# A change to a kernel

A Trainium2 kernel in raw Bass. Each change is traced through the code before it is run; then its result is given, and at the end why.

## The inputs

From the reference program:

~~~python
kernel_name = 'mk_hybrid_d1_jaxref_r8_17b80a'
~~~

The reference program's inputs, by name, type and shape:

~~~text
L0_attn_a_x: float32 [8, 256, 128]
L0_attn_a_norm_w: float32 [128]
L0_attn_a_norm_b: float32 [128]
L0_attn_a_W_in: float32 [512, 128]
L0_attn_a_conv_w: float32 [256, 4]
L0_attn_a_conv_b: float32 [256]
L0_attn_a_W_dt: float32 [256, 256]
L0_attn_a_b_dt: float32 [256]
L0_attn_a_W_B: float32 [16, 256]
L0_attn_a_W_C: float32 [16, 256]
L0_attn_a_D: float32 [256]
L0_attn_a_A_log: float32 [256, 16]
L0_attn_a_W_out: float32 [128, 256]
L0_attn_b_W_attn: float32 [128, 384]
L0_attn_b_b_attn: float32 [384]
L0_attn_b_W_proj: float32 [128, 128]
L0_attn_b_b_proj: float32 [128]
L0_ffn_Wr1: float32 [128, 32]
L0_ffn_br1: float32 [32]
L0_ffn_Wr2: float32 [32, 8]
L0_ffn_br2: float32 [8]
L0_ffn_Ws1: float32 [128, 512]
L0_ffn_bs1: float32 [512]
L0_ffn_Ws2: float32 [512, 128]
L0_ffn_bs2: float32 [128]
L0_ffn_We1: float32 [8, 128, 512]
L0_ffn_be1: float32 [8, 512]
L0_ffn_We2: float32 [8, 512, 128]
L0_ffn_be2: float32 [8, 128]
~~~

## The kernel

This version passes the check below. Parts that the changes do not touch are left out, as marked.

~~~python
from contextlib import ExitStack
import math
import concourse.bass as bass
from concourse import mybir
P = 128
F32 = mybir.dt.float32
BF16 = mybir.dt.bfloat16
U32 = mybir.dt.uint32
ALU = mybir.AluOpType
ACT = mybir.ActivationFunctionType
AX_X = mybir.AxisListType.X
def hybrid_block_kernel(nc, t, out):
    B, S, C = t["L0_attn_a_x"].shape
    T = B * S
    NT = T // P
    NCH, CT = 4, NT // 4
    CW = CT * P
    BPC = CW // S
    DI, NS = t["L0_attn_a_A_log"].shape
    KC = t["L0_attn_a_conv_w"].shape[1]
    NE, _, FI = t["L0_ffn_We1"].shape
    NI = FI // P
    RH = t["L0_ffn_Wr1"].shape[1]
    NH, HD = 16, C // 16
    NG, GH = 4, 4
    QT = S // P
    EPS = 1e-5
    assert C == P and DI == 2 * P and BPC == 2 and QT == 2 and NG * GH == NH
    with ExitStack() as ctx:
        def sb(name, shape, dt=F32):
            return ctx.enter_context(nc.sbuf_tensor(name, shape, dt))
        def sem(name):
            return ctx.enter_context(nc.semaphore(name))
        bank = [ctx.enter_context(nc.psum_tensor(f"bank{i}", [P, 512], F32)) for i in range(8)]
        X = sb("X", [P, NT, C])
        D = sb("D", [P, NT, C])
        U = sb("U", [P, NT, C])
# ... lines 38 to 40 left out
        ident = sb("ident", [P, P])
# ... lines 42 to 44 left out
        stage = sb("stage", [P, 2, CT, C])
        xnT = sb("xnT", [P, 2, CW])
# ... lines 47 to 49 left out
        st_r = sb("st_r", [P, NT])
# ... lines 51 to 81 left out
        NB, UB = -(-((2 * T + NE * (P - 1)) // P) // 4) * 4, 4
# ... lines 83 to 113 left out
        more = w_nat[:, 768:896].rearrange("p (e n) -> p e n", e=NE)
# ... lines 115 to 140 left out
        wat = sb("wat", [P, 3 * C])
        ra = arena[:, 8192:8320].rearrange("p (h i) -> p h i", h=2 * NH)
        rb = arena[:, 8320:8448].rearrange("p (h i) -> p h i", h=2 * NH)
        wqk = sb("wqk", [P, 2 * NH, 32])
        bat = arena[0:1, 9888:9888 + 2 * C]
        rope = arena[:, 10144:10400].rearrange("p (q h i) -> p q h i", q=2, h=2 * NH)
        bra = arena[0:1, 8448:8576].rearrange("p (h i) -> p h i", h=2 * NH)
        brb = arena[0:1, 8576:8704].rearrange("p (h i) -> p h i", h=2 * NH)
# ... lines 149 to 152 left out
        bqk = sb("bqk", [P, 2 * NG])
        bv = sb("bv", [P, C])
        bpj = sb("bpj", [P, C])
        wpj = sb("wpj", [P, C])
        qblk = arena[:, 0:8192].rearrange("p (s g j t) -> p s g j t", s=2, g=NG, j=GH)
        PR = arena[:, 8192:8192 + 3072].rearrange("p (s n) -> p s n", s=2)
        PT = arena[:, 11264:11264 + 3072].rearrange("p (s n) -> p s n", s=2)
        kT = arena[:, 14336:16384].rearrange("p (s g t) -> p s g t", s=2, g=NG)
        va = U[:].rearrange("p n c -> p (n c)").rearrange("p (s q h d) -> p s q h d", s=2, q=QT, h=NH)
        ngm = sb("ngm", [P, 2, QT, GH])
        conv_f = conv[:].rearrange("p s h t -> p (s h t)")
        oT = conv_f[:, 0:2 * S].rearrange("p (s t) -> p s t", s=2)
        rden = sb("rden", [P, 2, QT, GH])
        yat = conv_f[:, 2 * S:4 * S].rearrange("p (s q h d) -> p s q h d", s=2, q=QT, h=NH)
        yT = conv_f[:, 4 * S:6 * S].rearrange("p (s t) -> p s t", s=2)
        ld_x = sem("ld_x")
        ld_a = sem("ld_a")
        ld_f = sem("ld_f")
        ld_b = sem("ld_b")
        n_ld = {"x": 0, "a": 0, "f": 0, "b": 0}
        st_hole = sem("st_hole")
        st_zero = sem("st_zero")
        st_wbc = sem("st_wbc")
        st_tr = sem("st_tr")
        st_cp = sem("st_cp")
        st_const = sem("st_const")
        st_A = sem("st_A")
        st_rope = sem("st_rope")
# ... lines 181 to 187 stand in the diff
            return bass.ds(c * n, n)
        def bcast(ap, n):
            return ap.unsqueeze(ap.ndim).broadcast_to(list(ap.shape) + [n])
        act_steps = sem("act_steps")
        pool_steps = sem("pool_steps")
        def apart(engine, steps=act_steps):
            engine.sem_inc(steps, 1)
        LN = {k: {q: sem(f"{k}_{q}") for q in ("m", "c", "q", "v", "s", "r")} for k in ("ln0", "ln1", "lnf0", "lnb", "lnf1")}
        def ln_vector(v, k, src, dst):
            s = LN[k]
            nc.vector.tensor_reduce(st_sum[:], src, AX_X, ALU.add).then_inc(s["m"], 1)
            v.wait_ge(s["m"], 1)
            nc.vector.tensor_scalar(st_mean[:], st_sum[:], 1.0 / C, None, ALU.mult).then_inc(s["m"], 1)
            v.wait_ge(s["m"], 2)
            nc.vector.tensor_tensor(dst, src, bcast(st_mean[:], C), ALU.subtract).then_inc(s["c"], 1)
            v.wait_ge(s["q"], 1)
            nc.vector.tensor_reduce(st_sum[:], SQ[:].rearrange("p (n c) -> p n c", c=C), AX_X,
                                    ALU.add).then_inc(s["v"], 1)
            v.wait_ge(s["s"], 1)
            nc.vector.reciprocal(st_r[:], st_sd[:]).then_inc(s["r"], 1)
            v.wait_ge(s["r"], 1)
        def ln_scalar(a, k, src):
# ... lines 210 to 213 left out
            nc.scalar.activation(st_sd[:], st_sum[:], ACT.Sqrt, bias=eps_t[:, 0:1], scale=1.0 / C).then_inc(s["s"], 1)
        eps_t = sb("eps_t", [P, 1])
        one_t = sb("one_t", [P, 1])
        m1_st, m1_tr, m1_xn, m1_xz, m1_xe, m1_ze, m1_cd, m1_cv, m1_xc = (
            sem("m1_" + q) for q in ("st", "tr", "xn", "xz", "xe", "ze", "cd", "cv", "xc"))
        m2_mm, m2_ab, m2_ex, m2_re, m2_hi, m2_r, m2_md, m2_st, m2_ln = (
            sem("m2_" + q) for q in ("mm", "ab", "ex", "re", "hi", "r", "md", "st", "ln"))
        m3_dt, m3_dx, m3_a, m3_bb, m3_cb, m3_cs, m3_b, m3_sc, m3_hc, m3_ns, m3_ya, m3_y, m3_o, m3_x = (
            sem("m3_" + q) for q in ("dt", "dx", "a", "bb", "cb", "cs", "b", "sc", "hc", "ns", "ya", "y", "o", "x"))
        FS = {q: sem(f"f_{q}") for q in (
            "st", "tr", "xt", "r1", "r1s", "lg", "g", "ge", "ga", "mk", "pf", "ix", "eb", "py", "pd", "sc",
            "l1", "h", "l2", "x", "ld0", "ld1", "ld2", "ld3", "bt", "bx", "wc", "b1", "bh", "b2", "by", "bd", "so0", "so1", "so2", "so3", "dn")}
# ... lines 226 to 233 stand in the diff
                    step(i, j)
            for j in range(UB):
                step(NB // UB - 1, j)
        def exists(i, j):
            return j < UB or not isinstance(i, int)
        XB, RB = (0, 1, 6, 7), (2, 3, 4, 2)
        def ffn_scalar(a, k, ln):
            f = FS
            ln_scalar(a, ln, D)
            for c in range(NCH):
                a.wait_ge(f["tr"], c + 1 + k * RUN["tr"])
                nc.scalar.activation(xT[:, cols(c)], bank[XB[c]][:], ACT.Copy).then_inc(f["xt"], 1)
            a.wait_ge(f["st"], NCH + k * RUN["st"])
            for q in range(2):
                nc.scalar.activation(pay[:, q, :, 0:C], D[:], ACT.Copy).then_inc(f["py"], 1)
            a.wait_ge(f["ge"], 1 + k * RUN["ge"])
            nc.scalar.activation(gex[:], gex[:], ACT.Exp).then_inc(f["ga"], 1)
            a.wait_ge(f["ge"], 2 + k * RUN["ge"])
            nc.scalar.activation(wk[:, 1, :], wk[:, 0, :], ACT.Exp, scale=1.0 / 2).then_inc(f["ga"], 1)
            with a.Fori(0, NCH // 2) as i:
                for s in range(2):
                    c = 2 * i + s
                    a.wait_ge(f["l2"], c + 1 + k * RUN["l2"])
                    for b in range(NI):
                        a.wait_ge(f["l1"], c * NI + b + 1 + k * RUN["l1"])
                        nc.scalar.activation(hsT[s][:, b, :], bank[b][:], ACT.Silu,
                                             bias=b1s[:, b:b + 1]).then_inc(f["h"], 1)
            def x_out(i, j):
                a.wait_ge(f["bt"], i * UB + j + 1 + UB + k * RUN["bt"])
                nc.scalar.activation(xbT[:, j % UB, :], bank[j % 2][:, 0:P], ACT.Copy).then_inc(f["bx"], 1)
            def hidden(i, j):
                a.wait_ge(f["wc"], i * UB + j + 1 + k * RUN["wc"])
                a.wait_ge(f["b1"], i * UB + j + 1 + k * RUN["b1"])
                for b in range(NI):
                    last = nc.scalar.activation(hbT[:, j % UB, b, :], bank[2 + j % 2][:, b * P:(b + 1) * P], ACT.Silu,
                                                bias=wst[j % UB][:, FI + b:FI + b + 1])
                last.then_inc(f["bh"], 1)
            def step(i, j):
                if exists(i, j + 2):
                    x_out(i, j + 2)
                if exists(i, j + 1):
                    hidden(i, j + 1)
            x_out(0, 0)
            x_out(0, 1)
            hidden(0, 0)
            each_block(a, step)
        def ffn_pool(p, k):
# ... lines 281 to 289 left out
            for n in range(NT):
                for q in range(2):
                    nc.gpsimd.indirect_dma_start(slots[k], bass.IndirectOffsetOnAxis(ap=slot[:, q, n:n + 1], axis=0),
                                                 pay[:, q, n, :], None).then_inc(f["sc"], 16)
            with p.Fori(0, NB // UB) as i:
# ... lines 295 to 301 left out
        def ffn_sync(sp, k):
            f = FS
            sp.wait_ge(f["sc"], 16 * 2 * NT + k * RUN["sc"])
            with sp.Fori(0, NB // UB) as i:
                for u in range(UB):
                    n = i * UB + u
                    sp.wait_ge(f["bt"], n + 1 + k * RUN["bt"])
                    sp.wait_ge(f["bd"], n + 1 + k * RUN["bd"])
                    sp.dma_start(xrow[:, u, :], slots[k][bass.ds(n * P, P), :]).then_inc(f[f"ld{u}"], 16)
            for u in range(UB):
                sp.wait_ge(f[f"so{u}"], 16 * (NB // UB) + 16 + k * RUN["so"])
            yv = results.rearrange("(q n p) c -> p q n c", q=2, p=P)
            for c in range(NCH):
                for q in range(2):
                    sp.dma_start(yin[:, q, c * CT:(c + 1) * CT, :],
                                 yv[:, q, c * CT:(c + 1) * CT, :]).then_inc(f[f"ld{c}"], 16)
        def ffn_vector(v, k, ln):
            f = FS
            ln_vector(v, ln, X[:], D[:])
            for c in range(NCH):
                nc.vector.tensor_tensor(D[:, c * CT:(c + 1) * CT, :], D[:, c * CT:(c + 1) * CT, :],
                                        bcast(st_r[:, c * CT:(c + 1) * CT], C), ALU.mult).then_inc(f["st"], 1)
# ... lines 324 to 413 left out
            def step(i, j):
                if exists(i, j + 1):
                    where(i, j + 1)
                result(i, j)
                if exists(i, j + UB - 1):
                    weights(i, j + UB - 1)
# ... lines 420 to 427 left out
            for c in range(NCH):
                v.wait_ge(f[f"ld{c}"], (k + 1) * RUN["ld"])
                for q in range(2):
                    for n in range(c * CT, (c + 1) * CT):
                        if q:
                            v.wait_ge(f["dn"], n + c * CT + 1 + k * RUN["dn"])
                        nc.vector.scalar_tensor_tensor(out=X[:, n, :], in0=yin[:, q, n, :], scalar=wk[:, 3 - q, n:n + 1],
                                                       in1=X[:, n, :], op0=ALU.mult, op1=ALU.add).then_inc(f["dn"], 1)
            v.wait_ge(f["dn"], 2 * NT + k * RUN["dn"])
            assert g[0] == (k + 1) * RUN["g"]
        def ffn_tensor(pe, k):
            f = FS
            for c in range(NCH):
                pe.wait_ge(f["st"], c + 1 + k * RUN["st"])
                for n in range(CT):
                    last = nc.tensor.transpose(bank[XB[c]][:, n * P:(n + 1) * P], D[:, c * CT + n, :], ident[:])
                last.then_inc(f["tr"], 1)
# ... lines 445 to 469 left out
            def shared2(c):
                pe.wait_ge(f["h"], c * NI + NI + NI + k * RUN["h"])
                pe.wait_ge(f["x"], c + 1 + k * RUN["x"])
                for n in range(CT):
# ... lines 474 to 488 left out
            def turn(i, j):
                pe.wait_ge(f[f"ld{j % UB}"], 16 * (i + j // UB + 1) + k * RUN["ld"])
                pe.wait_ge(f["bx"], i * UB + j + 1 + k * RUN["bx"])
                nc.tensor.transpose(bank[j % 2][:, 0:P], xrow[:, j % UB, 0:C], ident[:]).then_inc(f["bt"], 1)
# ... lines 493 to 508 left out
                                            start=(b == 0), stop=(b == NI - 1))
                last.then_inc(f["b2"], 1)
            def step(i, j):
                if exists(i, j + 2):
                    turn(i, j + 2)
                if exists(i, j + 1):
                    layer1(i, j + 1)
                layer2(i, j)
            turn(0, 0)
# ... lines 518 to 530 stand in the diff
        def probsT(g, kt):
# ... lines 532 to 591 stand in the diff
                nc.vector.reciprocal(rden[:, g % 2, :, :], o[:, :, :, HD]).then_inc(f["rd"], 1)
# ... lines 593 to 664 stand in the diff
                        last = nc.tensor.matmul(bank[6][32 * j:32 * j + 32, kt * P:S], va[:, s, kt, GH * g + j, :],
                                                probsT(g, kt)[:, j, :], start=(kt == 0), stop=(kt == QT - 1),
                                                tile_position=(0, 32 * j), skip_group_check=True)
# ... lines 668 to 735 stand in the diff
            xv = t["L0_attn_a_x"].rearrange("b (q p) c -> p (b q) c", p=P)
            for c in range(NCH):
                sp.dma_start(X[:, c * CT:(c + 1) * CT, :], xv[:, c * CT:(c + 1) * CT, :]).then_inc(ld_x, 16)
            def load(key, s, dst, src, **how):
                sp.dma_start(dst, src, **how).then_inc(s, 16)
                n_ld[key] += 16
            def rows(v):
                return v.rearrange("(a n) -> a n", a=1)
            def column(dst, v, h=1):
                load("a", ld_a, dst, v.rearrange("(h p) -> p h", h=h), allow_slow_non_contiguous=True)
            load("a", ld_a, ident[:], t["c_ident"])
# ... lines 747 to 757 left out
            sp.wait_ge(st_wbc, 1)
# ... lines 759 to 761 left out
            load("b", ld_b, wat[:], t["L0_attn_b_W_attn"])
            load("b", ld_b, rope, t["c_rope"].partition_broadcast(P))
            load("b", ld_b, bat, rows(t["L0_attn_b_b_attn"])[:, 0:2 * C])
            load("b", ld_b, bv[:], t["L0_attn_b_b_attn"][2 * C:3 * C].partition_broadcast(P))
            load("b", ld_b, bpj[:], t["L0_attn_b_b_proj"].partition_broadcast(P))
            load("b", ld_b, wpj[:], t["L0_attn_b_W_proj"])
# ... lines 768 to 780 left out
            load("f", ld_f, br1[:], t["L0_ffn_br1"].rearrange("(p a) -> p a", a=1))
            load("f", ld_f, br2[:], t["L0_ffn_br2"].partition_broadcast(P))
            load("f", ld_f, iota[:], t["c_iota"].partition_broadcast(P))
            load("f", ld_f, iotaP[:], t["c_iotaP"].partition_broadcast(P))
            load("f", ld_f, fresh[:], t["c_fresh"].partition_broadcast(P))
            load("f", ld_f, dest[:], t["c_dest"])
            load("f", ld_f, tri[:], t["c_tri"])
            ffn_sync(sp, 0)
            ffn_sync(sp, 1)
# ... lines 790 to 797 stand in the diff
            pool.sem_inc(m3_hc, 4)
            nc.gpsimd.memset(hole[:, 0:C], 0.0).then_inc(st_hole, 1)
            nc.gpsimd.memset(hole[:, C:SW], float(4 * T)).then_inc(st_hole, 1)
            pool.wait_ge(st_hole, 2)
            half = NB // 2
            for u in range(UB):
                nc.gpsimd.dma_start(slots[u // 2].rearrange("(n p) w -> p n w", p=P)[:, u % 2 * half:(u % 2 + 1) * half, :],
                                    hole[:].unsqueeze(1).broadcast_to([P, half, SW])).then_inc(FS[f"so{u}"], 16)
            nc.gpsimd.memset(wbc_n, 0.0).then_inc(st_wbc, 1)
# ... lines 807 to 811 left out
            nc.gpsimd.memset(wqk[:], 0.0).then_inc(st_zero, 1)
# ... lines 813 to 816 left out
            nc.gpsimd.tensor_copy(identb[:], ident[:]).then_inc(st_const, 1)
            nc.gpsimd.tensor_copy(sel[:], sel_f).then_inc(st_const, 1)
            pool.wait_ge(ld_b, LOADED_B)
            nc.gpsimd.tensor_copy(cmask[:].rearrange("p (j k) -> p j k", k=P),
                                  cmask_f.unsqueeze(1).broadcast_to([P, 512 // P, P])).then_inc(st_const, 1)
            pool.wait_ge(ld_b, LOADED_B)
            n = 0
            for w, wa, wb, o in ((wat[:, 0:2 * C], ra, rb, wqk[:, :, 0:HD]),
                                 (bat, bra, brb, bqk_r[:, :, 0:HD])):
                p = w.shape[0]
                pair = w.rearrange("p (h i two) -> p h i two", h=2 * NH, two=2)
                turned = o.rearrange("p h (i two) -> p h i two", two=2)
                cos, sin = rope[0:p, 0, :, :], rope[0:p, 1, :, :]
                for first, second, op in ((0, 1, ALU.subtract), (1, 0, ALU.add)):
                    nc.gpsimd.tensor_tensor(wa, pair[:, :, :, first], cos, ALU.mult).then_inc(st_rope, 1)
                    nc.gpsimd.tensor_tensor(wb, pair[:, :, :, second], sin, ALU.mult).then_inc(st_rope, 1)
                    n += 2
                    pool.wait_ge(st_rope, n)
                    nc.gpsimd.tensor_tensor(turned[:, :, :, first], wa, wb, op).then_inc(st_rope, 1)
                    n += 1
                    pool.wait_ge(st_rope, n)
            with pool.Fori(0, NCH) as c:
                for n in range(NS):
                    pool.wait_ge(m3_cs, c * NS + n + 1 + 2)
                    for h in range(2):
                        k = 2 * n + h
                        pool.wait_ge(m3_sc, c * 2 * NS + k + 1 + NR)
                        nc.gpsimd.tensor_tensor(hst[:, k % NR, :], hst[:, k % NR, :], Csb[:, n % 2, :],
                                                ALU.mult).then_inc(m3_hc, 1)
            pool.wait_ge(m3_x, 2 * NCH)
            nc.gpsimd.memset(arena[:, 0:8192], 0.0).then_inc(st_qz, 1)
            nc.gpsimd.memset(va, 0.0).then_inc(st_qz, 1)
            pool.wait_ge(st_qz, 2)
            nc.gpsimd.memset(va[:, :, :, :, HD:HD + 1], 1.0).then_inc(st_qz, 1)
            ffn_pool(pool, 0)
            ffn_pool(pool, 1)
        @block.scalar
        def _(act):
            act.sem_inc(m1_xe, 4)
            act.sem_inc(m1_ze, 2)
            act.sem_inc(m1_xc, 4)
            act.sem_inc(m2_ab, 4)
            act.sem_inc(m2_hi, 2)
            act.sem_inc(m3_cs, 2)
# ... lines 861 to 867 stand in the diff
            ln_scalar(act, "ln1", D)
            act.wait_ge(ld_a, LOADED_A)
            with act.Fori(0, NCH // 2) as i:
                for s in range(2):
                    c = 2 * i + s
                    act.wait_ge(m1_tr, c + 1 + 2)
                    nc.scalar.activation(xnT[:, s, :], bank[6 + s][:], ACT.Identity, bias=nb[:, 0:1],
                                         scale=nw[:, 0:1]).then_inc(m1_xn, 1)
                    act.wait_ge(m1_cv, 2 * c + 2)
                    for h in range(2):
                        act.wait_ge(m1_xz, 4 * c + h + 1)
                        nc.scalar.activation(xpad[:, s, h, :, KC - 1:KC - 1 + S],
                                             bank[2 * s + h][:].rearrange("p (b t) -> p b t", b=BPC),
                                             ACT.Copy).then_inc(m1_xe, 1)
# ... lines 882 to 891 left out
            nc.scalar.activation(Am[:], Am[:], ACT.Exp).then_inc(st_A, 1)
            with act.Fori(0, NCH // 2) as i:
                for s in range(2):
                    c = 2 * i + s
                    for h in range(2):
                        act.wait_ge(m2_mm, 3 * c + h + 1)
                        apart(act)
                        nc.scalar.activation(dt_[:, h, cols(c)], bank[2 * s + h][:], ACT.Abs,
                                             bias=bdt[:, h:h + 1]).then_inc(m2_ab, 1)
                    act.wait_ge(m2_mm, 3 * c + 3)
                    apart(act)
                    nc.scalar.activation(BCs[:, cols(c)], bank[4 + s][:], ACT.Copy).then_inc(m2_hi, 1)
                    for h in range(2):
                        act.wait_ge(m2_ab, 2 * c + h + 1 + 4)
                        apart(act)
                        nc.scalar.activation(dt_[:, h, cols(c)], dt_[:, h, cols(c)], ACT.Exp,
                                             scale=-1.0).then_inc(m2_ex, 1)
            act.wait_ge(m2_ex, 2 * NCH)
            for h in range(2):
                nc.scalar.activation(dt_[:, h, :], dt_[:, h, :], ACT.Ln, bias=one_t[:, 0:1]).then_inc(m2_ln, 1)
            with act.Fori(0, NCH) as c:
                act.wait_ge(st_A, 2)
                for n in range(NS):
                    act.wait_ge(m3_cb, c * NS + n + 1)
                    act.wait_ge(m3_hc, c * 2 * NS + 2 * n + 2)
                    nc.scalar.activation(Csb[:, n % 2, :], bank[2 + n % 2][:], ACT.Copy).then_inc(m3_cs, 1)
                    for h in range(2):
# ... lines 919 to 922 left out
                        nc.scalar.activation(decay[:, k % NR, :, 1:S],
                                             dt_[:, h, cols(c)].rearrange("p (b t) -> p b t", b=BPC)[:, :, 1:S],
                                             ACT.Exp, scale=Am[:, h, n:n + 1]).then_inc(m3_a, 1)
# ... lines 926 to 928 left out
        @block.vector
        def _(v):
            v.sem_inc(m1_cv, 4)
            v.sem_inc(m2_re, 4)
            v.sem_inc(m2_r, 2)
            v.sem_inc(m3_sc, NR)
            v.sem_inc(m3_b, 4)
            v.sem_inc(m3_ya, 2)
# ... lines 937 to 944 stand in the diff
            v.wait_ge(LN["ln0"]["r"], 2)
            ln_vector(v, "ln1", U[:], D[:])
            for n, dst in enumerate((winT[:].rearrange("p a b -> p (a b)"), wdtT[:].rearrange("p a b c -> p (a b c)"),
                                     wboT[:].rearrange("p a b -> p (a b)"))):
                v.wait_ge(st_tr, n + 1)
                nc.vector.tensor_copy(dst, bank[n][:, 0:dst.shape[1]]).then_inc(st_cp, 1)
            v.wait_ge(ld_a, LOADED_A)
            with v.Fori(0, NCH // 2) as i:
                for s in range(2):
                    c = 2 * i + s
                    v.wait_ge(m1_tr, c + 1)
                    nc.vector.tensor_tensor(stage[:, s, :, :], D[:, chunk(c), :], bcast(st_r[:, chunk(c)], C),
                                            ALU.mult).then_inc(m1_st, 1)
                for s in range(2):
                    c = 2 * i + s
                    for k in range(KC):
                        for h in range(2):
                            src = xpad[:, s, h, :, k:k + S]
                            dst = conv[:, s, h, :].rearrange("p (b t) -> p b t", b=BPC)
                            if k == 0:
                                v.wait_ge(m1_xe, 2 * c + h + 1 + 4)
                                v.wait_ge(m1_xc, 2 * c + h + 1)
                                nc.vector.tensor_scalar(dst, src, cw[:, h, 0:1], cb[:, h:h + 1], ALU.mult,
                                                        ALU.add).then_inc(m1_cd, 1)
                                continue
                            v.wait_ge(m1_cd, c * (2 * KC - 2) + 2 * k + h - 1)
                            last = nc.vector.scalar_tensor_tensor(out=dst, in0=src, scalar=cw[:, h, k:k + 1], in1=dst,
                                                                  op0=ALU.mult, op1=ALU.add)
# ... lines 973 to 978 left out
            nc.vector.tensor_copy(bqk[:], bank[6][:, 0:2 * NG]).then_inc(st_bqc, 1)
            v.wait_ge(st_A, 1)
            nc.vector.tensor_scalar(Am[:], Am[:], -1.0, None, ALU.mult).then_inc(st_A, 1)
            with v.Fori(0, NCH // 2) as i:
                for s in range(2):
                    c = 2 * i + s
                    for h in range(2):
                        v.wait_ge(m2_ab, 2 * c + h + 1 + 4)
                        nc.vector.tensor_scalar(dtx[:, h, cols(c)], bank[2 * s + h][:], bdt[:, h:h + 1], 0.0, ALU.add,
# ... lines 988 to 997 left out
            with v.Fori(0, NCH) as c:
                for h in range(2):
                    v.wait_ge(m2_ln, h + 1)
                    nc.vector.tensor_tensor(dt_[:, h, cols(c)], dt_[:, h, cols(c)], dtx[:, h, cols(c)], ALU.add)\
                        .then_inc(m3_dt, 1)
                for h in range(2):
                    v.wait_ge(m3_dt, 2 * c + h + 1)
                    nc.vector.tensor_tensor(dtx[:, h, cols(c)], dt_[:, h, cols(c)], xc[:, h, cols(c)], ALU.mult)\
# ... lines 1006 to 1015 left out
                for k in range(2 * NS):
# ... lines 1017 to 1021 left out
                    nc.vector.tensor_tensor_scan(hst[:, k % NR, :], decay[:, k % NR, :, :].rearrange("p b t -> p (b t)"),
                                                 inp[:, k % NR, :], 0.0, ALU.mult, ALU.add).then_inc(m3_sc, 1)
                for h in range(2):
                    v.wait_ge(m3_ns, c * 2 * NS + 2 * NS - 1 + h + NR)
                    nc.vector.scalar_tensor_tensor(out=ybuf[:, h, :], in0=xc[:, h, cols(c)], scalar=Dv[:, h:h + 1],
                                                   in1=bank[4 + h][:], op0=ALU.mult, op1=ALU.add).then_inc(m3_ya, 1)
# ... lines 1028 to 1032 left out
                nc.vector.tensor_tensor(U[:, chunk(c), :], bank[6][:].rearrange("p (n c) -> p n c", c=C),
                                        U[:, chunk(c), :], ALU.add).then_inc(m3_x, 1)
# ... lines 1035 to 1043 left out
        def _(pe):
# ... lines 1045 to 1051 left out
            pe.sem_inc(AS["ot"], 2)
# ... lines 1053 to 1068 left out
            with pe.Fori(0, NCH // 2) as i:
# ... lines 1070 to 1075 left out
                for s in range(2):
                    c = 2 * i + s
                    pe.wait_ge(m1_xn, c + 1)
                    for e in range(4):
                        if e < 2:
                            dst = bank[2 * s + e]
                            pe.wait_ge(m1_xe, 2 * c + e + 1)
                        else:
                            dst = bank[4 + e - 2]
# ... lines 1085 to 1149 left out
def _constants():
    import numpy as np
    P, NS, NE, NH, HD = 128, 16, 8, 16, 8
# ... lines 1153 to 1183 left out
~~~

## The check

Each version is built for the chip and then run in the instruction-level simulator with its race detector on. The run must end, and the outputs must be finite and agree with the reference within bounds. A version can fail by a data race, a semaphore race, a deadlock, NaN or inf, wrong values, a read of memory that it has not written, or a refusal by the build. The simulator fills memory that was never written with NaN and refuses most reads of bytes that still belong to an earlier tile.

## Change 1, to the kernel above

~~~diff
--- before.py
+++ after.py
@@ -181,7 +181,7 @@
         st_bq = sem("st_bq")
         st_bqc = sem("st_bqc")
         st_qz = sem("st_qz")
-        s_out = sem("s_out")
+        out_done = sem("out_done")
         def chunk(c, n=CT):
             return bass.ds(c * n, n)
         def cols(c, n=CW):
@@ -226,8 +226,8 @@
         RUN = dict(st=NCH, tr=NCH, xt=NCH, r1=NCH, r1s=NCH, lg=NCH, g=2 * NT + 26, ge=2, ga=2, mk=1, pf=2, ix=1, eb=1,
                    py=2, pd=2, sc=16 * 2 * NT, l1=NCH * NI, h=NCH * NI, l2=NCH, x=NCH + 1, ld=16 * (NB // UB + 2), bt=NB, bx=NB, wc=NB,
                    b1=NB, bh=NB, b2=NB, by=NB, bd=NB, so=16 * NB // UB, dn=2 * NT)
-        AS = {q: sem(f"a_{q}") for q in ("st", "tr", "ln", "q", "k", "v", "ve", "s", "m", "se", "t", "te", "o", "oe",
-                                         "ot", "rd", "y", "yt", "ye", "p", "x", "xb")}
+        AS = {q: sem(f"a_{q}") for q in ("st", "tr", "q", "k", "v", "s", "m", "sa", "sv", "t", "ta", "tv", "o", "oe",
+                                         "ot", "rd", "y", "yt", "p", "xb")}
         def each_block(engine, step):
             with engine.Fori(0, NB // UB - 1) as i:
                 for j in range(UB):
@@ -518,13 +518,42 @@
             turn(0, 1)
             layer1(0, 0)
             each_block(pe, step)
-        KU = QU = NG // 2
-        SU, TU = KU + 3 * NG, QU + 3 * NG
+        SQ0, SK0 = 6, 8
+        TX, TV, TY, TP = 3, 7, 14, 15
         HQ = [(0, 0, GH), (1, 0, GH // 2), (1, GH // 2, GH // 2)]
-        def s_bank(s, u):
-            return bank[(SU * s + u) % 4]
-        def t_bank(u):
-            return bank[4 + u % 2]
+        def s_unit(g, r):
+            return (0, 3 * (g - 2) + r) if g >= 2 else (-1, 10 + 3 * g + r)
+        def t_unit(g, r):
+            return (0, 4, 8, 11)[g] + r
+        def owners(units, dve):
+            n, outs = {"v": 0, "a": 0}, []
+            for u in range(units):
+                who = "v" if u in dve else "a"
+                n[who] += 1
+                outs.append((who, n[who]))
+            return outs, n
+        S_OUT, S_N = owners(16, (SQ0, SQ0 + 1))
+        T_OUT, T_N = owners(16, (0, 1, 4, 5, TV, 8, 9, 11, 12, TP))
+        CREDIT = {"sa": S_N["a"] - 8, "ta": T_N["a"] - 1, "tv": T_N["v"] - 1}
+        def s_out(b, u):
+            who, n = S_OUT[u]
+            return AS["s" + who], (b + 1) * S_N[who] + n
+        def t_out(b, u):
+            who, n = T_OUT[u]
+            return AS["t" + who], (b + 1) * T_N[who] + n
+        def s_free(b, u):
+            return s_out(b, u - 4) if u >= 4 else s_out(b - 1, u + 12)
+        def t_free(b, u):
+            return t_out(b, u - 2) if u >= 2 else t_out(b - 1, u + 14)
+        def exps_done(b, g):
+            step, u = s_unit(g, 2)
+            return s_out(b + step, u)
+        def each_batch(engine, step):
+            with engine.Fori(0, B // 2 - 1) as i:
+                for s in range(2):
+                    step(2 * i + s, s, True)
+            step(B - 2, 0, True)
+            step(B - 1, 1, False)
         def probs(s, g, qt):
             kw = (qt + 1) * P
             return PR[:, g % 2, GH * P * qt:GH * P * qt + GH * kw].rearrange("p (j k) -> p j k", k=kw)
@@ -532,60 +561,104 @@
             qw = S - kt * P
             at = 0 if kt == 0 else GH * S
             return PT[:, g % 2, at:at + GH * qw].rearrange("p (j q) -> p j q", q=qw)
+        def pt_part(g, r):
+            return (probsT(g, 0)[:, :, 0:P], probsT(g, 0)[:, :, P:S], probsT(g, 1))[r]
         def attention_scalar(a):
             f = AS
             ln_scalar(a, "lnb", D)
-            def exps(b, s, g):
+            def exps(b, g):
                 a.wait_ge(f["t"], b * 3 * NG + 3 * g + 3)
                 for r, (qt, j0, nj) in enumerate(HQ):
                     a.wait_ge(f["m"], b * 3 * NG + 3 * g + r + 1)
                     kw = (qt + 1) * P
                     for j in range(nj):
-                        last = nc.scalar.activation(probs(s, g, qt)[:, j0 + j, :],
-                                                    s_bank(s, KU + 3 * g + r)[:, j * kw:(j + 1) * kw], ACT.Exp,
+                        last = nc.scalar.activation(probs(0, g, qt)[:, j0 + j, :],
+                                                    bank[s_unit(g, r)[1] % 4][:, j * kw:(j + 1) * kw], ACT.Exp,
                                                     bias=ngm[:, g % 2, qt, j0 + j:j0 + j + 1])
-                    last.then_inc(f["se"], 1)
-            def o_out(b, s, g):
+                    last.then_inc(f["sa"], 1)
+            def pt_out(b, g):
+                a.wait_ge(f["o"], b * NG + g + 1)
+                a.wait_ge(f["t"], b * 3 * NG + 3 * g + 3 + 6)
+                nc.scalar.activation(pt_part(g, 2), bank[4 + t_unit(g, 2) % 2][:].rearrange("p (j q) -> p j q", q=P),
+                                     ACT.Copy).then_inc(f["ta"], 1)
+            def o_out(b, g):
                 a.wait_ge(f["ot"], b * NG + g + 1)
                 a.wait_ge(f["o"], b * NG + g + 1 + 2)
                 nc.scalar.activation(oT[:, g % 2, :], bank[6][:, 0:S], ACT.Copy).then_inc(f["oe"], 1)
-            with a.Fori(0, B // 2) as i:
-                for s in range(2):
-                    b = 2 * i + s
-                    a.wait_ge(f["tr"], b + 1)
-                    nc.scalar.activation(xnT[:, s, 0:S], bank[7][:, 0:S], ACT.Copy).then_inc(f["ln"], 1)
-                    for u in range(KU):
-                        a.wait_ge(f["k"], b * KU + u + 1)
-                        for w in range(2):
-                            g = 2 * u + w
-                            last = nc.scalar.activation(kT[:, s, g, :], s_bank(s, u)[:, w * S:(w + 1) * S],
-                                                        ACT.Identity, bias=bqk[:, NG + g:NG + g + 1])
-                        last.then_inc(f["se"], 1)
-                    exps(b, s, 0)
-                    exps(b, s, 1)
-                    exps(b, s, 2)
-                    o_out(b, s, 0)
-                    exps(b, s, 3)
-                    for g in range(1, NG):
-                        o_out(b, s, g)
-                    a.wait_ge(f["yt"], b + 1)
-                    nc.scalar.activation(yT[:, s, :], bank[7][:, 0:S], ACT.Copy).then_inc(f["ye"], 1)
+            def x_out(b, s):
+                a.wait_ge(f["tr"], b + 1)
+                nc.scalar.activation(xnT[:, s, 0:S], bank[4 + TX % 2][:, 0:S], ACT.Copy).then_inc(f["ta"], 1)
+            def k_out(b, s):
+                for u in range(NG // 2):
+                    a.wait_ge(f["k"], b * (NG // 2) + u + 1)
+                    for w in range(2):
+                        g = 2 * u + w
+                        last = nc.scalar.activation(kT[:, s, g, :], bank[(SK0 + u) % 4][:, w * S:(w + 1) * S],
+                                                    ACT.Identity, bias=bqk[:, NG + g:NG + g + 1])
+                    last.then_inc(f["sa"], 1)
+            def step(b, s, more):
+                exps(b, 1)
+                pt_out(b, 0)
+                if more:
+                    x_out(b + 1, 1 - s)
+                else:
+                    a.sem_inc(f["ta"], 1)
+                exps(b, 2)
+                o_out(b, 0)
+                pt_out(b, 1)
+                exps(b, 3)
+                o_out(b, 1)
+                pt_out(b, 2)
+                o_out(b, 2)
+                if more:
+                    k_out(b + 1, 1 - s)
+                pt_out(b, 3)
+                o_out(b, 3)
+                if more:
+                    exps(b + 1, 0)
+                a.wait_ge(f["yt"], b + 1)
+                nc.scalar.activation(yT[:, s, :], bank[4 + TY % 2][:, 0:S], ACT.Copy).then_inc(f["ta"], 1)
+            x_out(0, 0)
+            k_out(0, 0)
+            exps(0, 0)
+            each_batch(a, step)
         def attention_vector(v):
             f = AS
             ln_vector(v, "lnb", X[:], D[:])
-            def maxima(b, s, g):
-                v.wait_ge(f["se"], b * SU + 3 * g + 3)
+            def rows_out(b, s):
+                nc.vector.tensor_tensor(stage[:, s, 0:QT, :], D[:, chunk(b, QT), :], bcast(st_r[:, chunk(b, QT)], C),
+                                        ALU.mult).then_inc(f["st"], 1)
+            def maxima(b, g):
+                step, u = s_unit(g, 2)
+                v.wait_ge(*exps_done(b if g >= 2 else b - 1, (g - 2) % NG))
                 for r, (qt, j0, nj) in enumerate(HQ):
                     v.wait_ge(f["s"], b * 3 * NG + 3 * g + r + 1)
-                    sc = s_bank(s, KU + 3 * g + r)[:].rearrange("p (j k) -> p j k", j=nj)
+                    sc = bank[s_unit(g, r)[1] % 4][:].rearrange("p (j k) -> p j k", j=nj)
                     nc.vector.tensor_reduce(ngm[:, g % 2, qt, j0:j0 + nj], sc, AX_X, ALU.max,
                                             negate=True).then_inc(f["m"], 1)
-            def pt_out(b, s, g):
+            def pt_out(b, g):
                 v.wait_ge(f["o"], b * NG + g + 1)
-                for r, dst in enumerate((probsT(g, 0)[:, :, 0:P], probsT(g, 0)[:, :, P:S], probsT(g, 1))):
+                for r in range(2):
                     v.wait_ge(f["t"], b * 3 * NG + 3 * g + r + 1 + 6)
-                    nc.vector.tensor_copy(dst, t_bank(QU + 3 * g + r)[:].rearrange("p (j q) -> p j q", q=P))\
-                        .then_inc(f["te"], 1)
+                    nc.vector.tensor_copy(pt_part(g, r),
+                                          bank[4 + t_unit(g, r) % 2][:].rearrange("p (j q) -> p j q", q=P))\
+                        .then_inc(f["tv"], 1)
+            def q_out(b, s):
+                for u in range(NG // 2):
+                    v.wait_ge(f["q"], b * (NG // 2) + u + 1)
+                    for j in range(GH):
+                        r = slice(32 * j, 32 * j + 32)
+                        last = nc.vector.tensor_tensor(
+                            qblk[r, s, 2 * u:2 * u + 2, j, :],
+                            bank[(SQ0 + u) % 4][r, :].rearrange("p (w t) -> p w t", w=2),
+                            bcast(bqk[r, 2 * u:2 * u + 2], S), ALU.add)
+                    last.then_inc(f["sv"], 1)
+            def v_out(b, s):
+                v.wait_ge(f["v"], b + 1)
+                nc.vector.tensor_tensor(
+                    va[:, s, :, :, 0:HD], bank[4 + TV % 2][:, 0:S].rearrange("p (q h d) -> p q h d", q=QT, h=NH),
+                    bv[:].rearrange("p (h d) -> p h d", h=NH).unsqueeze(1).broadcast_to([P, QT, NH, HD]),
+                    ALU.add).then_inc(f["tv"], 1)
             def norm(b, s, g):
                 v.wait_ge(f["ot"], b * NG + g + 1 + 2)
                 o = bank[7][:, (g % 2) * S:(g % 2 + 1) * S].rearrange("p (qt j d) -> p qt j d", qt=QT, j=GH)
@@ -593,72 +666,73 @@
                 v.wait_ge(f["rd"], b * NG + g + 1)
                 nc.vector.tensor_tensor(yat[:, s, :, GH * g:GH * (g + 1), :], o[:, :, :, 0:HD],
                                         bcast(rden[:, g % 2, :, :], HD), ALU.mult).then_inc(f["y"], 1)
-            with v.Fori(0, B // 2) as i:
-                for s in range(2):
-                    b = 2 * i + s
-                    nc.vector.tensor_tensor(stage[:, s, 0:QT, :], D[:, chunk(b, QT), :], bcast(st_r[:, chunk(b, QT)], C),
-                                            ALU.mult).then_inc(f["st"], 1)
-                for s in range(2):
-                    b = 2 * i + s
-                    for u in range(QU):
-                        v.wait_ge(f["q"], b * QU + u + 1)
-                        for j in range(GH):
-                            r = slice(32 * j, 32 * j + 32)
-                            last = nc.vector.tensor_tensor(
-                                qblk[r, s, 2 * u:2 * u + 2, j, :], t_bank(u)[r, :].rearrange("p (w t) -> p w t", w=2),
-                                bcast(bqk[r, 2 * u:2 * u + 2], S), ALU.add)
-                        last.then_inc(f["te"], 1)
-                    v.wait_ge(f["v"], b + 1)
-                    nc.vector.tensor_tensor(
-                        va[:, s, :, :, 0:HD], bank[6][:, 0:S].rearrange("p (q h d) -> p q h d", q=QT, h=NH),
-                        bv[:].rearrange("p (h d) -> p h d", h=NH).unsqueeze(1).broadcast_to([P, QT, NH, HD]),
-                        ALU.add).then_inc(f["ve"], 1)
-                    maxima(b, s, 0)
-                    maxima(b, s, 1)
-                    pt_out(b, s, 0)
-                    maxima(b, s, 2)
-                    pt_out(b, s, 1)
-                    maxima(b, s, 3)
-                    norm(b, s, 0)
-                    pt_out(b, s, 2)
-                    norm(b, s, 1)
-                    pt_out(b, s, 3)
-                    norm(b, s, 2)
-                    norm(b, s, 3)
-                    v.wait_ge(f["p"], b + 1)
-                    xb = X[:, chunk(b, QT), :]
-                    nc.vector.tensor_tensor(xb, bank[7][:, S:2 * S].rearrange("p (q c) -> p q c", q=QT), xb,
-                                            ALU.add).then_inc(f["x"], 1)
-                    v.wait_ge(f["x"], b + 1 + 1)
-                    nc.vector.tensor_tensor(xb, xb, bpj[:].unsqueeze(1).broadcast_to([P, QT, C]),
-                                            ALU.add).then_inc(f["xb"], 1)
+            def step(b, s, more):
+                pt_out(b, 0)
+                maxima(b, 2)
+                pt_out(b, 1)
+                maxima(b, 3)
+                norm(b, s, 0)
+                if more:
+                    v_out(b + 1, 1 - s)
+                else:
+                    v.sem_inc(f["tv"], 1)
+                pt_out(b, 2)
+                if more:
+                    q_out(b + 1, 1 - s)
+                norm(b, s, 1)
+                pt_out(b, 3)
+                norm(b, s, 2)
+                if more:
+                    maxima(b + 1, 0)
+                norm(b, s, 3)
+                if more:
+                    maxima(b + 1, 1)
+                if more and not (isinstance(b, int) and b + 2 >= B):
+                    rows_out(b + 2, s)
+                v.wait_ge(f["p"], b + 1)
+                xb = X[:, chunk(b, QT), :]
+                nc.vector.tensor_tensor(xb, bank[4 + TP % 2][:, 0:S].rearrange("p (q c) -> p q c", q=QT), xb,
+                                        ALU.add).then_inc(f["tv"], 1)
+                v.wait_ge(*t_out(b, TP))
+                nc.vector.tensor_tensor(xb, xb, bpj[:].unsqueeze(1).broadcast_to([P, QT, C]),
+                                        ALU.add).then_inc(f["xb"], 1)
+            rows_out(0, 0)
+            rows_out(1, 1)
+            q_out(0, 0)
+            v_out(0, 0)
+            maxima(0, 0)
+            maxima(0, 1)
+            each_batch(v, step)
             v.wait_ge(f["xb"], B)
         def attention_tensor(pe):
             f = AS
             def scores(b, s, g):
                 for r, (qt, j0, nj) in enumerate(HQ):
-                    u = KU + 3 * g + r
+                    step, u = s_unit(g, r)
                     kw = (qt + 1) * P
-                    pe.wait_ge(f["se"], b * SU + u + 1)
+                    if g == 0 and r == 0:
+                        pe.wait_ge(*s_out(b - 1, SQ0 + 1))
+                        pe.wait_ge(f["sa"], ((b - 1) + 1) * S_N["a"] + S_OUT[SK0 + 1][1])
+                    pe.wait_ge(*s_free(b + step, u))
                     for j in range(nj):
-                        nc.tensor.matmul(s_bank(s, u)[:, j * kw:(j + 1) * kw], qblk[:, s, g, j0 + j, qt * P:(qt + 1) * P],
+                        nc.tensor.matmul(bank[u % 4][:, j * kw:(j + 1) * kw], qblk[:, s, g, j0 + j, qt * P:(qt + 1) * P],
                                          kT[:, s, g, 0:kw], start=(j == 0), stop=False)
-                    diag = s_bank(s, u)[:].rearrange("p (j k) -> p j k", j=nj)[:, :, qt * P:(qt + 1) * P]
+                    diag = bank[u % 4][:].rearrange("p (j k) -> p j k", j=nj)[:, :, qt * P:(qt + 1) * P]
                     nc.tensor.matmul(diag, identb[:], cmask[:, 0:nj * P].rearrange("p (j k) -> p j k", j=nj),
                                      start=False, stop=True).then_inc(f["s"], 1)
             def transposes(b, s, g):
                 for r, (qt, kt) in enumerate(((0, 0), (1, 0), (1, 1))):
                     if r < 2:
-                        pe.wait_ge(f["se"], b * SU + KU + 3 * g + (1, 3)[r] + 4)
-                    pe.wait_ge(f["te"], b * TU + QU + 3 * g + r + 1)
+                        step, u = s_unit(g, (0, 2)[r])
+                        pe.wait_ge(*s_out(b + step, u))
+                    pe.wait_ge(*t_free(b, t_unit(g, r)))
                     for j in range(GH):
-                        last = nc.tensor.transpose(t_bank(QU + 3 * g + r)[:, j * P:(j + 1) * P],
+                        last = nc.tensor.transpose(bank[4 + t_unit(g, r) % 2][:, j * P:(j + 1) * P],
                                                    probs(s, g, qt)[:, j, kt * P:(kt + 1) * P], ident[:])
                     last.then_inc(f["t"], 1)
             def pv(b, s, g):
-                pe.wait_ge(f["te"], b * TU + QU + 3 * g + 3 + 2)
-                if g == 0:
-                    pe.wait_ge(f["ve"], b + 1)
+                pe.wait_ge(*t_out(b, t_unit(g, 1)))
+                pe.wait_ge(*t_out(b, t_unit(g, 2)))
                 pe.wait_ge(f["oe"], b * NG + g + 1)
                 for kt in range(QT):
                     for j in range(GH):
@@ -668,68 +742,80 @@
                 last.then_inc(f["o"], 1)
             def o_transposes(b, s, g):
                 pe.wait_ge(f["oe"], b * NG + g + 1 + 1)
-                if g > 0:
-                    pe.wait_ge(f["y"], b * NG + g)
+                pe.wait_ge(f["y"], b * NG + g + 1)
                 for qt in range(QT):
                     at = (g % 2) * S + qt * P
                     last = nc.tensor.transpose(bank[7][:, at:at + P], oT[:, g % 2, qt * P:(qt + 1) * P], ident[:])
                 last.then_inc(f["ot"], 1)
-            with pe.Fori(0, B // 2) as i:
-                for s in range(2):
-                    b = 2 * i + s
-                    pe.wait_ge(f["st"], b + 1)
-                    pe.wait_ge(f["x"], b + 1)
-                    for q in range(QT):
-                        last = nc.tensor.transpose(bank[7][:, q * P:(q + 1) * P], stage[:, s, q, :], ident[:])
-                    last.then_inc(f["tr"], 1)
-                    pe.wait_ge(f["ln"], b + 1)
-                    for u in range(QU):
-                        pe.wait_ge(f["te"], b * TU + u + 1)
-                        for w in range(2):
-                            last = nc.tensor.matmul(t_bank(u)[:, w * S:(w + 1) * S],
-                                                    wqk[:, GH * (2 * u + w):GH * (2 * u + w + 1), :],
-                                                    xnT[:, s, 0:S], start=True, stop=True)
-                        last.then_inc(f["q"], 1)
-                    for u in range(KU):
-                        pe.wait_ge(f["se"], b * SU + u + 1)
-                        for w in range(2):
-                            h0 = NH + GH * (2 * u + w)
-                            last = nc.tensor.matmul(s_bank(s, u)[:, w * S:(w + 1) * S], wqk[:, h0:h0 + GH, :],
-                                                    xnT[:, s, 0:S], start=True, stop=True)
-                        last.then_inc(f["k"], 1)
-                    pe.wait_ge(f["oe"], b * NG + 1)
-                    for q in range(QT):
-                        last = nc.tensor.matmul(bank[6][:, q * P:(q + 1) * P], xnT[:, s, q * P:(q + 1) * P],
-                                                wat[:, 2 * C:3 * C], start=True, stop=True)
-                    last.then_inc(f["v"], 1)
-                    pe.wait_ge(f["te"], b * TU + QU + 2)
-                    pe.wait_ge(f["se"], b * SU + KU + 4)
-                    scores(b, s, 0)
-                    scores(b, s, 1)
-                    transposes(b, s, 0)
-                    scores(b, s, 2)
-                    pv(b, s, 0)
-                    transposes(b, s, 1)
-                    scores(b, s, 3)
-                    o_transposes(b, s, 0)
-                    pv(b, s, 1)
-                    transposes(b, s, 2)
-                    o_transposes(b, s, 1)
-                    pv(b, s, 2)
-                    transposes(b, s, 3)
-                    o_transposes(b, s, 2)
-                    pv(b, s, 3)
-                    o_transposes(b, s, 3)
-                    pe.wait_ge(f["y"], b * NG + NG)
-                    for q in range(QT):
-                        last = nc.tensor.transpose(bank[7][:, q * P:(q + 1) * P],
-                                                   yat[:, s, q, :, :].rearrange("p h d -> p (h d)"), ident[:])
-                    last.then_inc(f["yt"], 1)
-                    pe.wait_ge(f["ye"], b + 1)
-                    for q in range(QT):
-                        last = nc.tensor.matmul(bank[7][:, S + q * P:S + (q + 1) * P], yT[:, s, q * P:(q + 1) * P],
-                                                wpj[:], start=True, stop=True)
-                    last.then_inc(f["p"], 1)
+            def x_transposes(b, s, first=False):
+                pe.wait_ge(f["st"], b + 1)
+                if not first:
+                    pe.wait_ge(*t_free(b - 1, TX))
+                for q in range(QT):
+                    last = nc.tensor.transpose(bank[4 + TX % 2][:, q * P:(q + 1) * P], stage[:, s, q, :], ident[:])
+                last.then_inc(f["tr"], 1)
+            def project(b, s, u0, what, first_head, first=False):
+                for u in range(NG // 2):
+                    if not first:
+                        pe.wait_ge(*s_free(b - 1, u0 + u))
+                    for w in range(2):
+                        h0 = first_head + GH * (2 * u + w)
+                        last = nc.tensor.matmul(bank[(u0 + u) % 4][:, w * S:(w + 1) * S], wqk[:, h0:h0 + GH, :],
+                                                xnT[:, s, 0:S], start=True, stop=True)
+                    last.then_inc(what, 1)
+            def values(b, s, first=False):
+                pe.wait_ge(f["ta"], T_N["a"] if first else t_out(b - 1, TX)[1])
+                if not first:
+                    pe.wait_ge(*t_free(b - 1, TV))
+                for q in range(QT):
+                    last = nc.tensor.matmul(bank[4 + TV % 2][:, q * P:(q + 1) * P], xnT[:, s, q * P:(q + 1) * P],
+                                            wat[:, 2 * C:3 * C], start=True, stop=True)
+                last.then_inc(f["v"], 1)
+            def step(b, s, more):
+                transposes(b, s, 0)
+                scores(b, s, 2)
+                if more:
+                    x_transposes(b + 1, 1 - s)
+                pv(b, s, 0)
+                transposes(b, s, 1)
+                scores(b, s, 3)
+                o_transposes(b, s, 0)
+                pv(b, s, 1)
+                if more:
+                    values(b + 1, 1 - s)
+                transposes(b, s, 2)
+                if more:
+                    project(b + 1, 1 - s, SQ0, f["q"], 0)
+                o_transposes(b, s, 1)
+                pv(b, s, 2)
+                if more:
+                    project(b + 1, 1 - s, SK0, f["k"], NH)
+                transposes(b, s, 3)
+                o_transposes(b, s, 2)
+                pv(b, s, 3)
+                if more:
+                    scores(b + 1, 1 - s, 0)
+                o_transposes(b, s, 3)
+                if more:
+                    scores(b + 1, 1 - s, 1)
+                pe.wait_ge(f["y"], b * NG + NG + 1)
+                pe.wait_ge(*t_free(b, TY))
+                for q in range(QT):
+                    last = nc.tensor.transpose(bank[4 + TY % 2][:, q * P:(q + 1) * P],
+                                               yat[:, s, q, :, :].rearrange("p h d -> p (h d)"), ident[:])
+                last.then_inc(f["yt"], 1)
+                pe.wait_ge(*t_out(b, TY))
+                for q in range(QT):
+                    last = nc.tensor.matmul(bank[4 + TP % 2][:, q * P:(q + 1) * P], yT[:, s, q * P:(q + 1) * P],
+                                            wpj[:], start=True, stop=True)
+                last.then_inc(f["p"], 1)
+            x_transposes(0, 0, first=True)
+            values(0, 0, first=True)
+            project(0, 0, SQ0, f["q"], 0, first=True)
+            project(0, 0, SK0, f["k"], NH, first=True)
+            scores(0, 0, 0)
+            scores(0, 0, 1)
+            each_batch(pe, step)
         block = ctx.enter_context(nc.Block())
         @block.sync
         def _(sp):
@@ -790,8 +876,8 @@
             ov = out.rearrange("b (q p) c -> p (b q) c", p=P)
             for c in range(NCH):
                 sp.wait_ge(FS["dn"], 2 * (c + 1) * CT + RUN["dn"])
-                sp.dma_start(ov[:, c * CT:(c + 1) * CT, :], X[:, c * CT:(c + 1) * CT, :]).then_inc(s_out, 16)
-            sp.wait_ge(s_out, 16 * NCH)
+                sp.dma_start(ov[:, c * CT:(c + 1) * CT, :], X[:, c * CT:(c + 1) * CT, :]).then_inc(out_done, 16)
+            sp.wait_ge(out_done, 16 * NCH)
         LOADED_A, LOADED_F, LOADED_B = n_ld["a"], n_ld["f"], n_ld["b"]
         @block.gpsimd
         def _(pool):
@@ -861,7 +947,8 @@
             act.sem_inc(FS["h"], NI)
             act.sem_inc(FS["bx"], 2)
             act.sem_inc(FS["bh"], 2)
-            act.sem_inc(AS["se"], 4)
+            act.sem_inc(AS["sa"], CREDIT["sa"])
+            act.sem_inc(AS["ta"], CREDIT["ta"])
             act.sem_inc(AS["oe"], 1)
             act.wait_ge(st_zero, 8)
             ln_scalar(act, "ln0", U)
@@ -937,8 +1024,8 @@
             v.sem_inc(FS["x"], 2)
             v.sem_inc(FS["by"], UB)
             v.sem_inc(FS["bd"], UB)
-            v.sem_inc(AS["te"], 2)
-            v.sem_inc(AS["x"], 1)
+            v.sem_inc(AS["tv"], CREDIT["tv"])
+            v.sem_inc(AS["y"], 1)
             v.wait_ge(ld_x, 16 * NCH)
             ln_vector(v, "ln0", X[:], U[:])
             nc.vector.tensor_tensor(U[:], U[:], bcast(st_r[:], C), ALU.mult).then_inc(LN["ln0"]["r"], 1)
~~~

### Trace

1. Hunks in order.
 - `s_out` semaphore becomes `out_done`.
 - The `AS` set drops ln, ve, se, te, oe-side names such as x and ye, and adds sa, sv, ta, tv.
 - Unit numbering: 16 score units per batch on banks 0-3, 16 transpose units on banks 4-5.
 - ACT, DVE and PE attention bodies are rebuilt as a pipeline across batches.
 - Output DMA uses the renamed semaphore.
 - Initial credits: sa, ta, oe on ACT; tv, y on DVE.

2. Names. `s_out` is now a function, and both uses of the old semaphore moved to `out_done`. `oe` is still in `AS`. No printed line uses a removed name; the PE credits for `t` and `o` are in left-out lines, whose offsets (+6, +2) the new waits keep.

3. Score counts. `S_OUT` gives units 6 and 7 to DVE and the other 14 to ACT, so units 0-5 are a1..a6, 8-9 are a7-a8, and 10-15 are a9..a14. Credit sa is 14-8 = 6. The prologue `k_out(0,0)` raises sa to 7 and 8, `exps(0,0)` to 9..11, step 0 `exps(b,1)` to 12..14, and `exps(b,2)` to 15..17. `s_out(0,0)` asks for 14+1 = 15, which agrees. sv starts at 0 and reaches 2 after `q_out(0,0)`; `s_out(-1,7)` asks for 2.

4. Transpose counts. DVE owns 0,1,4,5,7,8,9,11,12,15 (10); ACT owns 2,3,6,10,13,14 (6). Credits are tv 9 and ta 5. Prologue `x_out` makes ta 6, which `values(first=True)` awaits; `v_out` makes tv 10. Step 0 `pt_out` makes tv 11 = `t_out(0,0)`. ACT issues 2, 3, 6, 10, 13, 14, and DVE 0, 1, 4, 5, 7, 8, 9, 11, 12, 15, matching their numbers.

5. Do bank reuses collide? Score unit u waits for u-4, on the same bank because 16 is a multiple of 4: unit 0 waits for 12 of the previous batch, unit 10 for 6. Transpose unit u waits for u-2. The projection (15) waits only for unit 14, but its bank's predecessor 13 is also ACT's and completes earlier on that strict FIFO, so bank 5 is free. Bank 6: `pv` waits `oe` at b*4+g+1 with one credit, hence the preceding `o_out`. Bank 7: `o_transposes` waits `y` at b*4+g+1 with one credit, hence the preceding norm. These close.

6. Does the removed `ve` wait leave `va` unguarded? `v_out(b+1)` gives tv unit 7 in step b, and `pv(b+1,0)` waits for tv unit 1 of the next batch, a later count. Closed. `kT` and `qblk`: the first `scores` of g = 0 waits sv for unit 7 and sa for unit 9; later groups follow it on PE. Closed.

7. SBUF slot reuse. `rows_out(b+2,s)` overwrites the stage slot read by `x_transposes(b)`; DVE has by then waited for `t` of batch b, which PE issued later, and matmuls complete in order. PR slot: `exps(b+1,0)` waits t at (b+1)*12+3, which less 6 is through group 2 of batch b. PT: `pt_out` waits for `o` two groups back. ngm: `maxima` waits for exps of g-2. `rows_out` stops after B-1: loop b reaches B-3, and b = B-2 is an int and skipped.

8. Deadlock? Middle step, PE order. `transposes(b,1)` unit 5 needs `x_out(b+1)`, which needs `tr`, issued earlier. `scores(b,3)` unit 4 needs `exps(b,2)`, which needs `maxima(b,2)`, fed by earlier `scores(b,2)`. `transposes(b,2)` unit 9 needs `v_out(b+1)`, behind norm 0, fed by earlier `o_transposes(b,0)`. `transposes(b,3)` unit 13 needs `pt_out(b,3)` on DVE, behind q_out and norm 1, both fed earlier. `pv(b,3)` needs ACT past `k_out(b+1)`, fed earlier. `scores(b+1,1)` unit 14 needs `exps(b+1,0)`, whose maxima sit after norm 2. The last projection needs yT behind `exps(b+1,0)`. No cycle.

9. Last batch, `more` False. Skipped units 3 and 7 are replaced by `a.sem_inc(f["ta"], 1)` and `v.sem_inc(f["tv"], 1)`. On DVE the bare increment follows `norm(b,s,0)`, which waits for `rd` of a reciprocal issued after `pt_out(b,1)`; the strict FIFO makes the earlier tv copies complete. Closed.

10. On ACT the lines are `pt_out(b, 0)`, ending in an activation with `.then_inc(f["ta"], 1)`, and directly `a.sem_inc(f["ta"], 1)`. Does anything make the bare increment follow completion of that activation? No wait stands between. The Trainium skill's PSUM page says a sequencer-only increment waits for prior instructions to be dispatched, not completed, so it can fire first.

11. Numbers at b = B-1: ta stands at 6B after yT of the previous batch. `pv(B-1,0)` waits `t_out(B-1,2)`, ta >= 6B+1. Either the activation's increment or the bare one reaches 6B+1. Should the bare one come first, PE may read `probsT(0,1)` while ACT is still writing it, and `transposes(B-1,1)` unit 4 may overwrite bank 4 under that read. No other wait in `pv` covers unit 2: tv covers units 0-1, and `oe` covers the prior `o_out`, issued before it. In earlier batches both increments come from ACT activations in order, so the fault belongs to the last batch alone.

12. Weighing. Counts, slots, banks and order otherwise close. The one exposed place is the wait on ta met by two increments on ACT without mutual ordering. It is ambiguous at the semaphore before it is a data race on PT, so a semaphore race is the expected report. Uncertainty remains over whether the simulator treats a bare increment as ordered behind the preceding ACT instruction, in which case the version would pass.

Verdict before the run: it fails with a semaphore race (chance of passing: 42 in 100).

### Result

The version failed with a semaphore race.

~~~text
SemaphoreRace: PE (I-5868) waits for semaphore $227 a_ta >= 49, which can be met by Activation (I-1926) (incremented it to 49) and also by Activation (I-1927) (incremented it to 50): on hardware the wait may pass after either.
~~~

## Trying a fix

Steps 10 and 11 found this fault. With B = 8 and six ACT units, `t_out(7, 2)` is `a_ta >= 49`: I-1926 is `pt_out(b, 0)`, and I-1927 is the bare increment to 50. The increment needs a wait for the former's completion.

~~~diff
--- before.py
+++ after.py
@@ -603,4 +603,5 @@
                     x_out(b + 1, 1 - s)
                 else:
+                    a.wait_ge(*t_out(b, t_unit(0, 2)))
                     a.sem_inc(f["ta"], 1)
                 exps(b, 2)
~~~

The new wait asks for 49, which `pt_out(b, 0)` itself supplies, so the increment to 50 follows the counted one and totals stay unchanged. It waits only on earlier ACT work, so no new cycle arises. The DVE twin already follows the `rd` wait in `norm`, whose reciprocal completes after the `tv` copies. The remaining risk is that the detector does not accept that ordering, or that a later last-batch fault was hidden. Chance of passing: 86 in 100.

The patched version passed the check.

The pass confirms that ordering ACT's bare increment behind its own activation is enough for the check; the patched version was not run on a chip. The patch cures the fault. It gives up only the chance for ACT to issue past `pt_out(b, 0)` before that completes, in the last batch. The unpatched `v.sem_inc(f["tv"], 1)` passed as it stands, behind the `rd` wait in `norm`, so no other printed place shows a need for mending.

## Why change 1 failed

The deciding rule is in the Trainium skill's PSUM page: a sequencer-only increment waits for earlier instructions to be dispatched, not completed. Before the change, the increments of `se` and `te` inside the batches all came from compute instructions of one engine, and bare increments stood only at the start as credits.

A chip could be harmed too. The bare increment can release `pv` while ACT is still writing `probsT(0, 1)`, and `transposes(7,1)` unit 4 can then write bank 4 while ACT reads unit 2 from it. That damage was not run.

The trace in hindsight. Steps 10 and 11 decided it and hold. Recounts agree: sa credit 6, ta credit 5, tv credit 9, and ta at 48 when the last batch begins.

The first result settles step 12's doubt: the checker does not treat a bare increment as ordered behind the preceding ACT instruction. Step 9 rests on the `rd` wait implying that the earlier tv copies have completed. The patched version passed with DVE's bare increment left alone, so the check accepts that order; this shows nothing further about a chip. Step 2 leans on left-out lines for the `t` and `o` credits.

To carry over. When a skipped unit in a pipelined tail is replaced by a bare `sem_inc` on a counting semaphore, take each wait that does not count the bare increment, and check that the bare increment is ordered either after that wait or after the completion of the increments which the wait counts. A wait for the engine's own earlier increment, directly or through the increment of a later compute instruction of the same engine, gives the second order. Without either order the bare increment can land before the preceding instruction finishes and stand in for its increment.
